# A change to a kernel

A Trainium2 kernel in raw Bass. Each change is traced through the code before it is run; then its result is given, and at the end why.

## The inputs

From the reference program:

~~~python
kernel_name = 'mk_prb_d1_jaxref_r8_16d3a0'
~~~

The reference program's inputs, by name, type and shape:

~~~text
L0_attn_u: float32 [16, 512, 128]
L0_attn_dt: float32 [64]
L0_attn_A: float32 [64]
L0_attn_Bmat: float32 [128, 64]
L0_attn_C: float32 [64, 128]
L0_attn_D: float32 [128]
L0_attn_norm_w: float32 [128]
L0_ffn_wqkv: float32 [2, 128, 1536]
L0_ffn_q_scale: float32 [2, 64]
L0_ffn_k_scale: float32 [2, 64]
L0_ffn_wo: float32 [2, 512, 128]
L0_ffn_ln_g: float32 [2, 128]
L0_ffn_ln_b: float32 [2, 128]
L0_ffn_w1: float32 [2, 128, 682]
L0_ffn_b1: float32 [2, 682]
L0_ffn_w2: float32 [2, 341, 128]
L0_ffn_b2: float32 [2, 128]
~~~

## The kernel

This version passes the check below. Parts that the changes do not touch are left out, as marked.

~~~python
from contextlib import ExitStack
import numpy as np
import concourse.bass as bass
from concourse import mybir
F32 = mybir.dt.float32
F32R = mybir.dt.float32r
BF16 = mybir.dt.bfloat16
ALU = mybir.AluOpType
ACT = mybir.ActivationFunctionType
AX = mybir.AxisListType
P = 128
NB = 16
SEQ = 512
D = 128
TILES = SEQ // P
HEADS = 8
PAIRS = HEADS // 2
DH = 64
WIN = 64
INNER = HEADS * DH
HID = D * 4 * 2 // 3
LAYERS = 2
S = 64
HB = 3
HM = -(-HID // HB)
HROWS = [min(HM, HID - HM * j) for j in range(HB)]
QK_SCALE = 8.0
MASKED = -1e30
STEPS = LAYERS * NB
# ... lines 30 to 38 left out
    both = lambda a, b: np.concatenate([a, b], axis=-1)
# ... lines 40 to 44 left out
def masks():
    r, c = np.arange(P)[:, None], np.arange(P + WIN)[None, :]
    seen = (r <= c) & (c <= r + WIN)
    q_mask = np.stack([seen & (c >= WIN), seen], 1)
    k, q = np.arange(WIN)[:, None], np.arange(WIN)[None, :]
    own, before, none = k <= q, k >= q, np.zeros((WIN, WIN), bool)
    first = np.concatenate([np.concatenate([own, before], 1), np.concatenate([none, own], 1)], 0)
    later = np.concatenate([np.concatenate([own, before], 1), np.concatenate([before, own], 1)], 0)
    k_mask = np.stack([first, later], 1)
    add = lambda m: np.where(m, np.float32(0), np.float32(MASKED)).astype(np.float32)
    return add(q_mask), add(k_mask)
def selectors():
    sel = np.zeros((2 * HEADS, HEADS, P), np.float32)
    for h in range(HEADS):
        row = 4 * (h % 2) + h // 2
        sel[row, h] = sel[HEADS + row, h] = -1.0
    return sel
def wait(eng, sem, value):
    if not (isinstance(value, int) and value <= 0):
        eng.wait_ge(sem, value)
def build(nc, i, out, acc_dram):
    u_tok = i["u"].rearrange("b (t p) d -> b p t d", p=P)
    out_tok = out.rearrange("b (t p) d -> b p t d", p=P)
    acc_tok = acc_dram.rearrange("b (t p) d -> b p t d", p=P)
    with ExitStack() as ctx:
        def sb(name, shape, dt=F32):
            return ctx.enter_context(nc.sbuf_tensor(name, shape, dt))
        w = {
# ... lines 73 to 80 left out
            "wqkv_hi": sb("wqkv_hi", [P, LAYERS, 3 * INNER], F32R),
            "wqkv_lo": sb("wqkv_lo", [P, LAYERS, 3 * INNER], F32R),
            "w1_hi": sb("w1_hi", [P, LAYERS, 2 * HID], F32R),
            "w1_lo": sb("w1_lo", [P, LAYERS, 2 * HID], F32R),
            "wo_hi": sb("wo_hi", [P, LAYERS, PAIRS, D], F32R),
            "wo_lo": sb("wo_lo", [P, LAYERS, PAIRS, D], F32R),
            "w2": sb("w2", [HM, LAYERS, HB, D]),
            "b1": sb("b1", [HM, LAYERS, 2 * HB]),
            "b2": sb("b2", [P, LAYERS]),
            "xT": sb("xT", [P, NB * SEQ]),
        }
        with ExitStack() as first:
            first_pass(nc, first, i, u_tok, acc_tok, w)
        with ExitStack() as layers:
            layer_steps(nc, layers, acc_tok, out_tok, w)
LAG = 5
def first_pass(nc, ctx, i, u_tok, acc_tok, w):
    def sb(name, shape, dt=F32):
        return ctx.enter_context(nc.sbuf_tensor(name, shape, dt))
    def pb(name, shape, dt=F32):
        return ctx.enter_context(nc.psum_tensor(name, shape, dt))
    def sem(name):
        return ctx.enter_context(nc.semaphore(name))
    wqkv_raw = sb("wqkv_raw", [P, LAYERS, 3 * INNER])
    w1_raw = sb("w1_raw", [P, LAYERS, 2 * HID])
    wo_raw = sb("wo_raw", [P, LAYERS, PAIRS, D])
    w1_scaled = sb("w1_scaled", [P, LAYERS, 2 * HID])
    q_mask_raw = sb("q_mask_raw", [P, 2, P + WIN])
    k_mask_raw = sb("k_mask_raw", [P, 2, P])
    sel_raw = sb("sel_raw", [2 * HEADS, HEADS, P])
    rot_raw = sb("rot_raw", [P, 2, TILES, 2, DH])
    scales = sb("scales", [P, LAYERS, 2, DH])
    b1_raw = sb("b1_raw", [HM, LAYERS, 2 * HB])
# ... lines 114 to 125 left out
    var_eps = sb("var_eps", [P, 2, TILES])
    rstd = sb("rstd", [P, 2, TILES])
    xn = sb("xn", [P, 2, TILES, D])
    spare = sb("spare", [P, 1])
# ... lines 130 to 137 left out
    p_x = [pb(f"p_x{h}", [P, SEQ]) for h in range(2)]
    p_u = [pb(f"p_u{h}", [P, SEQ]) for h in range(2)]
    p_proj = [pb(f"p_proj{h}", [P, SEQ]) for h in range(2)]
    p_y = [pb(f"p_y{h}", [P, SEQ]) for h in range(2)]
    early_in, late_in, u_in = sem("early_in"), sem("late_in"), [sem(f"u_in{h}") for h in range(2)]
    set_up, ones_ready, col_done, sigm, expd, b_ready = sem("set_up"), sem("ones_ready"), sem("col_done"), sem("sigm"), sem("expd"), sem("b_ready")
    hi_split, wo_split, w1_ready, folded = sem("hi_split"), sem("wo_split"), sem("w1_ready"), sem("folded")
    u_stat, u_mv, u_var, u_rstd = sem("u_stat"), sem("u_mv"), sem("u_var"), sem("u_rstd")
    xn_ready, scaled_done, squares_done, sums_ready, rms_ready = (
        sem("xn_ready"), sem("scaled_done"), sem("squares_done"), sem("sums_ready"), sem("rms_ready"))
    un_ready, xn_turned, un_turned = sem("un_ready"), sem("xn_turned"), sem("un_turned")
    x_copied, un_copied, projected, driven = sem("x_copied"), sem("un_copied"), sem("projected"), sem("driven")
    scanned, y_done, acc_ready, acc_out = sem("scanned"), sem("y_done"), sem("acc_ready"), sem("acc_out")
# ... lines 151 to 154 left out
    late = [(rot_raw[:, 0], i["rot_cos"]), (rot_raw[:, 1], i["rot_sin"]),
            (q_mask_raw[:, :, :], i["q_mask"]), (k_mask_raw[:, :, :], i["k_mask"]), (sel_raw[:, :, :], i["sel"])]
    for l in range(LAYERS):
        late += [(scales[:, l, 0, :], i["q_scale"][l:l + 1, :].partition_broadcast(P)),
                 (scales[:, l, 1, :], i["k_scale"][l:l + 1, :].partition_broadcast(P)),
                 (ln_g[:, l:l + 1], vec(i["ln_g"][l])), (ln_b[:, l:l + 1], vec(i["ln_b"][l])),
                 (w["b2"][:, l:l + 1], vec(i["b2"][l])),
                 (wo_raw[:, l], i["wo"][l].rearrange("(c p) d -> p c d", p=P)),
                 (wqkv_raw[:, l], i["wqkv"][l]), (w1_raw[:, l], i["w1"][l])]
        for j in range(HB):
            late.append((w["w2"][0:HROWS[j], l, j], i["w2"][l, HM * j:HM * j + HROWS[j], :]))
            for a in range(2):
                at = a * HID + HM * j
                late.append((b1_raw[0:HROWS[j], l, HB * a + j:HB * a + j + 1], vec(i["b1"][l, at:at + HROWS[j]])))
    def iterations(eng, step, last, after_two=None, before_drain=None):
        for n in range(NB // 2):
            step(n, n % 2)
            if n == 1 and after_two:
                after_two()
        with eng.Fori(NB // 4, NB // 2) as p:
            for half in range(2):
                step(2 * p + half, half)
        for n in range(NB, NB + last + 1):
            step(n, n % 2)
            if n == NB and before_drain:
                before_drain()
    def there(b):
        return not isinstance(b, int) or 0 <= b < NB
    def scale_tables(eng, l):
        for t in range(TILES):
            eng.tensor_tensor(w["cos"][:, l, t], rot_raw[:, 0, t], scales[:, l], ALU.mult)
            for h in range(2):
                eng.tensor_tensor(w["sin"][:, l, t, :, 32 * h:32 * h + 32], rot_raw[:, 1, t, :, 32 * h:32 * h + 32],
                                  scales[:, l, :, 32 - 32 * h:64 - 32 * h], ALU.mult)
    def tile_of_u(b, t):
        return u[:, bass.ds(b * SEQ + t * D, D)]
# ... lines 191 to 193 left out
        def load(b, half):
            wait(sp, u_in[half], 16 * (b // 2))
            sp.dma_start(u[:, b * SEQ:(b + 1) * SEQ].rearrange("p (t d) -> p t d", t=TILES), u_tok[b]).then_inc(u_in[half], 16)
# ... lines 197 to 210 left out
    def _(pool):
        def step(n, half):
            if there(n - 1):
                b, h = n - 1, 1 - half
                pool.wait_ge(sums_ready, b + 1)
                wait(pool, un_ready, b - 1)
                nc.gpsimd.tensor_tensor(rms[:, h], sums_eps[:, h], w["minus_half"][:, 0:TILES], ALU.pow).then_inc(rms_ready, 1)
            if there(n):
                pool.wait_ge(u_var, n + 1)
                wait(pool, xn_ready, n - 1)
                nc.gpsimd.tensor_tensor(rstd[:, half], var_eps[:, half], w["minus_half"][:, 0:TILES], ALU.pow).then_inc(u_rstd, 1)
        def constants():
            pool.wait_ge(late_in, 16 * len(late))
            for l in range(LAYERS):
                nc.gpsimd.tensor_scalar(w1_scaled[:, l], w1_raw[:, l], ln_g[:, l:l + 1], None, ALU.mult).then_inc(w1_ready, 1)
            scale_tables(nc.gpsimd, 1)
            pool.wait_ge(wo_split, 1)
            nc.gpsimd.tensor_tensor(w["wo_lo"][:, :], wo_raw[:, :], w["wo_hi"][:, :].bitcast(F32), ALU.subtract)
            for l in range(LAYERS):
                pool.wait_ge(hi_split, 2 * l + 2)
                nc.gpsimd.tensor_tensor(w["w1_lo"][:, l], w1_scaled[:, l], w["w1_hi"][:, l].bitcast(F32), ALU.subtract)
        pool.memset(w["minus_half"][:, :], -0.5).then_inc(set_up, 1)
        pool.wait_ge(set_up, 1)
        iterations(pool, step, 0, before_drain=constants)
    @block.vector
# ... lines 236 to 238 left out
            def chained(instruction):
                instruction.then_inc(col_done, 1)
                count[0] += 1
                dve.wait_ge(col_done, count[0])
# ... lines 243 to 264 left out
        def step(n, half):
            if there(n - 4):
                b = n - 4
                dve.wait_ge(driven, b + 1)
                wait(dve, y_done, b - 1)
                nc.vector.tensor_tensor_scan(states[0:S, half], decay[:, :], drive[:, half], 0.0,
                                             ALU.mult, ALU.add).then_inc(scanned, 1)
            if there(n - 5):
                b = n - 5
                at = bass.ds(b * SEQ, SEQ)
                dve.wait_ge(y_done, b + 1)
                nc.vector.tensor_tensor(u[:, at], p_y[1 - half][:, :], u[:, at], ALU.add).then_inc(acc_ready, 1)
            if there(n):
                dve.wait_ge(u_in[half], 16 * (n // 2) + 16 if isinstance(n, int) else 8 * (n - half) + 16)
                for t in range(TILES):
                    last = nc.vector.bn_stats(stats[:, half, t], tile_of_u(n, t))
                last.then_inc(u_stat, 1)
            if there(n - 1):
                b, h = n - 1, 1 - half
                dve.wait_ge(u_rstd, b + 1)
                nc.vector.tensor_tensor(scaled[:, h], mv[:, h, :, 1], rstd[:, h], ALU.mult).then_inc(scaled_done, 1)
                wait(dve, un_ready, b - 1)
                for t in range(TILES):
                    last = nc.vector.tensor_scalar(xn[:, h, t], tile_of_u(b, t), mv[:, h, t, 0:1],
                                                   rstd[:, h, t:t + 1], ALU.subtract, ALU.mult)
                last.then_inc(xn_ready, 1)
                dve.wait_ge(scaled_done, b + 1)
                nc.vector.tensor_tensor(squares[:, h], scaled[:, h], rstd[:, h], ALU.mult).then_inc(squares_done, 1)
            if there(n):
                dve.wait_ge(u_stat, n + 1)
                nc.vector.memset(spare[:, :], 0.0)
                for t in range(TILES):
                    last = nc.vector.bn_aggr(mv[:, half, t], stats[:, half, t])
                last.then_inc(u_mv, 1)
            if there(n - 1):
                dve.wait_ge(squares_done, n)
                nc.vector.tensor_scalar(sums_eps[:, 1 - half], squares[:, 1 - half], 1e-6, None, ALU.add).then_inc(sums_ready, 1)
            if there(n):
                dve.wait_ge(u_mv, n + 1)
                nc.vector.tensor_scalar(var_eps[:, half], mv[:, half, :, 1], 1e-5, None, ALU.add).then_inc(u_var, 1)
        def constants():
            dve.wait_ge(late_in, 16 * len(late))
            nc.vector.tensor_copy(w["ident_b"][:, :], w["ident"][:, :])
            nc.vector.tensor_copy(w["q_mask"][:, :, :], q_mask_raw[:, :, :])
            nc.vector.tensor_copy(w["k_mask"][:, :, :], k_mask_raw[:, :, :])
            nc.vector.tensor_copy(w["sel"][:, :, :], sel_raw[:, :, :])
            scale_tables(nc.vector, 0)
            for l in range(LAYERS):
                dve.wait_ge(hi_split, 2 * l + 1)
                nc.vector.tensor_tensor(w["wqkv_lo"][:, l], wqkv_raw[:, l], w["wqkv_hi"][:, l].bitcast(F32), ALU.subtract)
# ... lines 315 to 321 left out
                    nc.vector.tensor_tensor(w["b1"][0:HROWS[j], l, at:at + 1], p_x[0][0:HROWS[j], 6 * l + at:6 * l + at + 1],
                                            b1_raw[0:HROWS[j], l, at:at + 1], ALU.add)
    @block.scalar
    def _(act):
# ... lines 326 to 329 left out
        def step(n, half):
            if there(n - 2):
                b = n - 2
                act.wait_ge(rms_ready, b + 1)
                act.wait_ge(xn_ready, b + 1)
                wait(act, un_turned, b - 1)
                for t in range(TILES):
                    last = nc.scalar.activation(un[:, half, t], xn[:, half, t], ACT.Copy, scale=rms[:, half, t:t + 1])
                last.then_inc(un_ready, 1)
            if there(n - 3):
                b, h = n - 3, 1 - half
                act.wait_ge(projected, b + 1)
                wait(act, scanned, b - 1)
                nc.scalar.activation(drive[:, h], p_proj[h][0:S, :], ACT.Copy, scale=col[:, 2:3]).then_inc(driven, 1)
            if there(n - 1):
                b, h = n - 1, 1 - half
                act.wait_ge(xn_turned, b + 1)
                nc.scalar.copy(w["xT"][:, bass.ds(b * SEQ, SEQ)], p_x[h][:, :]).then_inc(x_copied, 1)
            if there(n - 2):
                b = n - 2
                act.wait_ge(un_turned, b + 1)
                wait(act, projected, b - 1)
                nc.scalar.copy(unT[:, half], p_u[half][:, :]).then_inc(un_copied, 1)
            if there(n - 5):
                b = n - 5
                act.wait_ge(acc_ready, b + 1)
                act.dma_start(acc_tok[b], u[:, bass.ds(b * SEQ, SEQ)].rearrange("p (t d) -> p t d", t=TILES)).then_inc(acc_out, 16)
        def constants():
            act.wait_ge(late_in, 16 * len(late))
            nc.scalar.copy(w["wo_hi"][:, :], wo_raw[:, :]).then_inc(wo_split, 1)
            for l in range(LAYERS):
                nc.scalar.copy(w["wqkv_hi"][:, l], wqkv_raw[:, l]).then_inc(hi_split, 1)
                act.wait_ge(w1_ready, l + 1)
                nc.scalar.copy(w["w1_hi"][:, l], w1_scaled[:, l]).then_inc(hi_split, 1)
        iterations(act, step, LAG, before_drain=constants)
        act.wait_ge(acc_out, 16 * NB)
    @block.tensor
    def _(pe):
        def step(n, half):
            if there(n - 4):
                b = n - 4
                pe.wait_ge(scanned, b + 1)
                wait(pe, acc_ready, b - 1)
                for t in range(TILES):
                    last = nc.tensor.matmul(p_y[half][:, t * P:(t + 1) * P], states[:, half, t * P:(t + 1) * P], c_d[:, :],
                                            start=True, stop=True)
                last.then_inc(y_done, 1)
            if there(n - 3):
                b, h = n - 3, 1 - half
                if isinstance(b, int) and b == 0:
                    pe.wait_ge(b_ready, 1)
                pe.wait_ge(un_copied, b + 1)
                wait(pe, driven, b - 1)
                nc.tensor.matmul(p_proj[h][0:S, :], b_mat[:, :], unT[:, h], start=True, stop=True).then_inc(projected, 1)
            if there(n - 1):
                b, h = n - 1, 1 - half
                pe.wait_ge(xn_ready, b + 1)
                wait(pe, x_copied, b - 1)
                for t in range(TILES):
                    last = nc.tensor.transpose(p_x[h][:, t * P:(t + 1) * P], xn[:, h, t], w["ident"][:, :])
                last.then_inc(xn_turned, 1)
            if there(n - 2):
                b = n - 2
                pe.wait_ge(un_ready, b + 1)
                wait(pe, un_copied, b - 1)
                for t in range(TILES):
                    last = nc.tensor.transpose(p_u[half][:, t * P:(t + 1) * P], un[:, half, t], w["ident"][:, :])
                last.then_inc(un_turned, 1)
# ... lines 398 to 402 left out
        for l in range(LAYERS):
            for j in range(HB):
                for a in range(2):
                    at = a * HID + HM * j
                    last = nc.tensor.matmul(p_x[0][0:HROWS[j], 6 * l + HB * a + j:6 * l + HB * a + j + 1],
                                            w1_raw[:, l, at:at + HROWS[j]], ln_b[:, l:l + 1], start=True, stop=True)
        last.then_inc(folded, 1)
def layer_steps(nc, ctx, acc_tok, out_tok, w):
    def sb(name, shape, dt=F32):
        return ctx.enter_context(nc.sbuf_tensor(name, shape, dt))
    def pb(name, shape, dt=F32):
        return ctx.enter_context(nc.psum_tensor(name, shape, dt))
    def sem(name):
        return ctx.enter_context(nc.semaphore(name))
# ... lines 417 to 438 left out
    oT = sb("oT", [P, 2, PAIRS, P])
    oT_hi = sb("oT_hi", [P, PAIRS, SEQ], F32R)
    oT_lo = sb("oT_lo", [P, PAIRS, SEQ], F32R)
    x1 = sb("x1", [P, SEQ])
    h2 = sb("h2", [P, SEQ + 1])
    stats = sb("stats_f", [P, TILES, 6])
    spare = sb("spare_f", [P, 1])
    mv = sb("mv_f", [P, TILES, 2])
    var_eps = sb("var_eps_f", [P, TILES])
    rs = sb("rs", [P, TILES])
    h2_tok = sb("h2_tok", [P, TILES, P])
    hn = sb("hn", [P, TILES, P])
    hn_hi = sb("hn_hi", [P, SEQ], F32R)
    hn_lo = sb("hn_lo", [P, SEQ], F32R)
    gate = sb("gate", [HM, HB, SEQ])
    gated = sb("gated", [HM, HB, SEQ])
    x2 = sb("x2", [P, SEQ])
    acc = sb("acc", [P, SEQ])
    p_qk = pb("p_qk", [P, 2, INNER])
    p_v = pb("p_v", [P, 512])
    p_t = pb("p_t", [P, 512])
    p_bank = {bank: pb(f"p_bank{bank}", [P, 512])[:, :] for bank in (4, 5, 6)}
    p_query = [p_bank[bank][:, 0:2 * (P + WIN)] for bank in (4, 5, 6, 4)]
# ... lines 462 to 474 left out
    pv_done, den_ready, o_ready, o_turned, oT_ready = sem("pv_done"), sem("den_ready"), sem("o_ready"), sem("o_turned"), sem("oT_ready")
    o_hi_ready, o_lo_ready, h2_late_ready = sem("o_hi_ready"), sem("o_lo_ready"), sem("h2_late_ready")
    wo_done, x1_ready, h2_ready, h2_turned, h2_copied = sem("wo_done"), sem("x1_ready"), sem("h2_ready"), sem("h2_turned"), sem("h2_copied")
    stat_done, mv_done, var_ready, rs_ready = sem("stat_done"), sem("mv_done"), sem("var_ready"), sem("rs_ready")
    hn_ready, hn_turned, hn_hi_ready, hn_lo_ready = sem("hn_ready"), sem("hn_turned"), sem("hn_hi_ready"), sem("hn_lo_ready")
    gate_done, up_done, gelu_ready, gated_ready = sem("gate_done"), sem("up_done"), sem("gelu_ready"), sem("gated_ready")
    w2_done, x2_ready, x2_turned, ffn_done = sem("w2_done"), sem("x2_ready"), sem("x2_turned"), sem("ffn_done")
    acc_in, result_ready, out_stored = sem("acc_in"), sem("result_ready"), sem("out_stored")
    def run(eng, step):
        step(0, 0, None, None)
        step(1, 0, 0, None)
        with eng.Fori(2, NB) as s:
            step(s, 0, 0, 0)
        step(NB, 1, 0, 0)
        step(NB + 1, 1, 1, 0)
        with eng.Fori(NB + 2, STEPS) as s:
            step(s, 1, 1, 1)
        step(STEPS, None, 1, 1)
        step(STEPS + 1, None, None, 1)
    def slots(s, layer, before, tail):
        new, old = layer is not None, before is not None
        for t in range(TILES):
            yield (t, 4 * s + t, new, (new if t >= 2 else old), (new if t >= 3 else old),
                   old and t == 3, tail is not None and t < 3)
# ... lines 499 to 501 left out
        def step(s, layer, before, tail):
            for t, n, new, scored, weighed, begun, ended in slots(s, layer, before, tail):
                if new:
                    sp.wait_ge(v_copied, n + 1)
                    sp.dma_start(v_mix[0:WIN, t, :, 0:DH], v_own[0:WIN, t, :, 0:DH]).then_inc(v_mixed[t], 16)
                    if t < TILES - 1:
                        wait(sp, pv_done, 2 * (n - 3) + 2)
                        sp.dma_start(v_mix[WIN:P, t + 1, :, 0:DH], v_own[WIN:P, t, :, 0:DH]).then_inc(v_mixed[t], 16)
                if tail == 1 and t == 3 and not (isinstance(s, int) and s == STEPS + 1):
                    b = s - NB - 1
                    sp.wait_ge(out_stored, 16 * b)
                    sp.dma_start(acc[:, :].rearrange("p (t d) -> p t d", t=TILES), acc_tok[b]).then_inc(acc_in, 16)
        sp.dma_start(acc[:, :].rearrange("p (t d) -> p t d", t=TILES), acc_tok[0]).then_inc(acc_in, 16)
        run(sp, step)
    @block.gpsimd
    def _(pool):
        def rest_of_o(r, v):
            at = slice(P * v, P * (v + 1))
            pool.wait_ge(o_hi_ready, r + 1)
            nc.gpsimd.tensor_tensor(oT_lo[:, :, at], oT[:, v % 2], oT_hi[:, :, at].bitcast(F32), ALU.subtract).then_inc(o_lo_ready, 1)
        def step(s, layer, before, tail):
            for t, n, new, scored, weighed, begun, ended in slots(s, layer, before, tail):
                if ended and t == 0:
                    pool.wait_ge(var_ready, s - 1)
                    nc.gpsimd.tensor_tensor(rs[:, :], var_eps[:, :], w["minus_half"][:, 0:TILES], ALU.pow).then_inc(rs_ready, 1)
                if weighed and not begun:
                    rest_of_o(n - 3, (t - 3) % TILES)
                if new:
                    pool.wait_ge(ss_ready, n + 1)
                    wait(pool, qkn_ready, n)
                    nc.gpsimd.tensor_tensor(rn[:, :], ss_clip[:, :], w["minus_half"][:, :], ALU.pow).then_inc(rn_ready, 1)
                    pool.wait_ge(rot_done, 2 * n + 2)
                    wait(pool, k_turned, n - 1)
                    nc.gpsimd.tensor_tensor(qk_n[:, t % 2].rearrange("p h d -> p (h d)"),
                                            rot_a[:, :, :, :].rearrange("p a h d -> p (a h d)"),
                                            rot_b[:, :, :, :].rearrange("p a h d -> p (a h d)"), ALU.add).then_inc(added, 1)
                    pool.wait_ge(rn_ready, n + 1)
                    pool.wait_ge(added, n + 1)
                    nc.gpsimd.tensor_tensor(qk_n[:, t % 2], qk_n[:, t % 2],
                                            rn[:, :].unsqueeze(2).to_broadcast([P, 2 * HEADS, DH]), ALU.mult).then_inc(qkn_ready, 1)
                if weighed and begun:
                    rest_of_o(n - 3, 0)
        run(pool, step)
    @block.scalar
    def _(act):
        def split_rounded(s):
            at = (s % NB) * SEQ
            wait(act, qk_done, 8 * s)
            nc.scalar.copy(h_hi[0:WIN, :], xT[0:WIN, bass.ds(at, SEQ)])
            nc.scalar.copy(h_hi[WIN:P, 1:SEQ], xT[WIN:P, bass.ds(at, SEQ - 1)]).then_inc(h_hi_ready, 1)
        def copy_o(r, v):
            act.wait_ge(o_turned, r + 1)
            wait(act, o_lo_ready, r - 1)
            nc.scalar.copy(oT[:, v % 2], p_t[:, :].rearrange("p (j c) -> p j c", j=PAIRS)).then_inc(oT_ready, 1)
        def round_o(r, v):
            act.wait_ge(oT_ready, r + 1)
            nc.scalar.copy(oT_hi[:, :, P * v:P * (v + 1)], oT[:, v % 2]).then_inc(o_hi_ready, 1)
        def square(n, part):
            act.wait_ge(qk_done, 2 * n + part + 1)
            nc.scalar.activation(sq[:, HEADS * part:HEADS * (part + 1), :].rearrange("p h d -> p (h d)"),
                                 p_qk[:, part, :], ACT.Square).then_inc(sq_done, 1)
        def gelu(k, layer, j):
            r = HROWS[j]
            act.wait_ge(gate_done, HB * (k - 1) + j + 1)
            nc.scalar.activation(gate[0:r, j], p_v[0:r, :], ACT.Gelu,
                                 bias=w["b1"][0:r, layer, HB + j:HB + j + 1]).then_inc(gelu_ready, 1)
        def exp(m, g):
            act.wait_ge(st_done, 2 * m + g + 1)
            wait(act, pv_done, 2 * m + g - 1)
            nc.scalar.activation(probs[g][:, :, :, :].rearrange("p j w q -> p (j w q)"),
                                 p_st[g].rearrange("p j q -> p (j q)"), ACT.Exp, scale=QK_SCALE).then_inc(p_ready, 1)
        def step(s, layer, before, tail):
            for t, n, new, scored, weighed, begun, ended in slots(s, layer, before, tail):
                m, u = n - 2, (t - 2) % TILES
                if scored:
                    act.wait_ge(k_turned, m + 1)
                    tile = slice(WIN + P * u, WIN + P * (u + 1))
                    k_blocks = p_bank[4].rearrange("p (j c) -> p j c", j=PAIRS)
                    nc.scalar.copy(kT_hi[:, :, tile], k_blocks)
                    nc.scalar.copy(kT[:, :, tile], k_blocks).then_inc(kT_ready, 1)
                if new:
                    act.wait_ge(v_done, n + 1)
                    nc.scalar.copy(v_own[:, t, :, 0:DH], p_v[:, :].rearrange("p (h d) -> p h d", h=HEADS)).then_inc(v_copied, 1)
                if ended and t == 1:
                    gelu(s - 1, tail, 0)
                if ended and t == 2:
                    gelu(s - 1, tail, 2)
                if weighed and not begun and ended and t >= 1:
                    copy_o(n - 3, (t - 3) % TILES)
                if new:
                    wait(act, ss_ready, n)
                    square(n, 0)
                if weighed and not begun and not (ended and t >= 1):
                    copy_o(n - 3, (t - 3) % TILES)
                if new:
                    square(n, 1)
                if weighed and not begun:
                    round_o(n - 3, (t - 3) % TILES)
                if new and t == 3 and not (isinstance(s, int) and s + 1 == STEPS):
                    split_rounded(s + 1)
                if begun:
                    act.wait_ge(x1_ready, s)
                    nc.scalar.copy(h2[0:WIN, 0:SEQ], x1[0:WIN, :]).then_inc(h2_ready, 1)
                    if weighed:
                        copy_o(n - 3, 0)
                elif ended and t == 1:
                    gelu(s - 1, tail, 1)
                if scored:
                    exp(m, 0)
                if begun:
                    act.wait_ge(h2_turned, s)
                    nc.scalar.copy(h2_tok[:, :, :].rearrange("p t d -> p (t d)"), p_v[:, :]).then_inc(h2_copied, 1)
                    if weighed:
                        round_o(n - 3, 0)
                if scored:
                    exp(m, 1)
                if ended and t == 0:
                    act.wait_ge(hn_turned, s - 1)
                    nc.scalar.copy(hn_hi[:, :], p_bank[6]).then_inc(hn_hi_ready, 1)
                if tail == 1 and t == 3:
                    b = s - NB - 2
                    act.wait_ge(result_ready, b + 1)
                    act.dma_start(out_tok[b], acc[:, :].rearrange("p (t d) -> p t d", t=TILES)).then_inc(out_stored, 16)
# ... lines 625 to 629 left out
    def _(dve):
        def split_rest(s):
            at = (s % NB) * SEQ
            dve.wait_ge(h_hi_ready, s + 1)
            nc.vector.tensor_tensor(h_lo[0:WIN, :], xT[0:WIN, bass.ds(at, SEQ)], h_hi[0:WIN, :].bitcast(F32), ALU.subtract)
            nc.vector.tensor_tensor(h_lo[WIN:P, 1:SEQ], xT[WIN:P, bass.ds(at, SEQ - 1)],
                                    h_hi[WIN:P, 1:SEQ].bitcast(F32), ALU.subtract).then_inc(h_lo_ready, 1)
        def weighed_mean(m, g):
            dve.wait_ge(pv_done, 2 * m + g + 1)
            nc.vector.reciprocal(rden[:, g, :], p_oh[:, :, DH]).then_inc(den_ready, 1)
            dve.wait_ge(den_ready, 2 * m + g + 1)
            wait(dve, o_turned, m)
            nc.vector.tensor_tensor(o_tok[:, :, g, :], p_oh[:, :, 0:DH],
                                    rden[:, g, :].unsqueeze(2).to_broadcast([P, PAIRS, DH]), ALU.mult).then_inc(o_ready, 1)
        def maxima(m, unit):
            g, b = unit // 2, unit % 2
            dve.wait_ge(s_done, 4 * m + unit + 1)
            nc.vector.tensor_reduce(mx[:, g, 2 * b:2 * b + 2],
                                    p_query[unit].rearrange("p (b c) -> p b c", b=2), AX.X, ALU.max).then_inc(max_done, 1)
        def rotate(layer, t, n, part):
            dve.wait_ge(sq_done, 2 * n + part + 1)
            heads = p_qk[:, part, :].rearrange("p (h d) -> p h d", h=HEADS)
            for half in range(2):
                to, other = slice(32 * half, 32 * half + 32), slice(32 - 32 * half, 64 - 32 * half)
                nc.vector.tensor_tensor(rot_b[:, part, :, to], heads[:, :, other],
                                        w["sin"][:, layer, t, part, to].unsqueeze(1).to_broadcast([P, HEADS, 32]), ALU.mult)
            nc.vector.tensor_tensor(rot_a[:, part], heads, w["cos"][:, layer, t, part].unsqueeze(1).to_broadcast([P, HEADS, DH]),
                                    ALU.mult).then_inc(rot_done, 1)
        def gated_values(k, layer, j):
            r = HROWS[j]
            dve.wait_ge(up_done, HB * (k - 1) + j + 1)
            dve.wait_ge(gelu_ready, HB * (k - 1) + j + 1)
            nc.vector.scalar_tensor_tensor(gated[0:r, j], p_t[0:r, :], w["b1"][0:r, layer, j:j + 1], gate[0:r, j],
                                           ALU.add, ALU.mult).then_inc(gated_ready, 1)
        def step(s, layer, before, tail):
            for t, n, new, scored, weighed, begun, ended in slots(s, layer, before, tail):
                m = n - 2
                if scored:
                    dve.wait_ge(q_turned, m + 1)
                    nc.vector.tensor_copy(qT[:, :, :].rearrange("p j c -> p (j c)"), p_t[:, :]).then_inc(qT_ready, 1)
                    dve.wait_ge(qT_ready, m + 1)
                    nc.vector.tensor_copy(qT_hi[:, :, :], qT[:, :, :]).then_inc(q_hi_ready, 1)
                if weighed:
                    weighed_mean(n - 3, 0)
                if tail is not None and t == 1:
                    dve.wait_ge(hn_hi_ready, s - 1)
                    nc.vector.tensor_tensor(hn_lo[:, :], p_bank[6], hn_hi[:, :].bitcast(F32), ALU.subtract).then_inc(hn_lo_ready, 1)
                if tail == 1 and t == 3:
                    b = s - NB - 2
                    dve.wait_ge(x2_turned, b + 1)
                    dve.wait_ge(acc_in, 16 * (b + 1))
                    nc.vector.tensor_tensor(acc[:, :], p_bank[6], acc[:, :], ALU.add).then_inc(result_ready, 1)
                if scored:
                    for unit in range(3):
# ... lines 684 to 686 left out
                if scored:
# ... lines 688 to 690 left out
                    nc.vector.tensor_copy(mx_b[:, 0, :], mx[:, :, :].rearrange("p g j -> p (g j)")).then_inc(mx_hi, 1)
                    dve.wait_ge(mx_hi, m + 1)
                    nc.vector.tensor_tensor(mx_b[:, 1, :], mx[:, :, :].rearrange("p g j -> p (g j)"), mx_b[:, 0, :],
                                            ALU.subtract).then_inc(mx_ready, 1)
                if ended and t == 0:
                    dve.wait_ge(stat_done, s - 1)
                    nc.vector.memset(spare[:, :], 0.0)
                    for c in range(TILES):
                        last = nc.vector.bn_aggr(mv[:, c], stats[:, c])
                    last.then_inc(mv_done, 1)
                    dve.wait_ge(mv_done, s - 1)
                    nc.vector.tensor_scalar(var_eps[:, :], mv[:, :, 1], 1e-5, None, ALU.add).then_inc(var_ready, 1)
                if scored:
                    dve.wait_ge(mx_turned, m + 1)
# ... lines 705 to 722 left out
                if begun:
                    x_at = bass.ds((s - 1 - NB * before) * SEQ, SEQ)
                    dve.wait_ge(wo_done, s)
                    nc.vector.tensor_tensor(x1[:, :], p_v[:, :], xT[:, x_at], ALU.add).then_inc(x1_ready, 1)
                if new:
                    dve.wait_ge(ss_sum, n + 1)
                    wait(dve, rn_ready, n)
                    nc.vector.tensor_scalar(ss_clip[:, :], ss[:, :], 1e-24, None, ALU.max).then_inc(ss_ready, 1)
                if begun:
                    dve.wait_ge(x1_ready, s)
                    wait(dve, h2_turned, s - 1)
                    nc.vector.tensor_copy(h2[WIN:P, 1:SEQ + 1], x1[WIN:P, :]).then_inc(h2_late_ready, 1)
                if new:
                    rotate(layer, t, n, 1)
# ... lines 737 to 745 left out
                if ended and t == 2:
                    dve.wait_ge(w2_done, s - 1)
                    if tail == 0:
                        nc.vector.scalar_tensor_tensor(xT[:, bass.ds((s - 2) * SEQ, SEQ)], p_v[:, :], w["b2"][:, 0:1], x1[:, :],
                                                       ALU.add, ALU.add).then_inc(ffn_done, 1)
                    else:
                        b = s - NB - 2
                        nc.vector.scalar_tensor_tensor(x2[:, :], p_v[:, :], w["b2"][:, 1:2], x1[:, :],
                                                       ALU.add, ALU.add).then_inc(x2_ready, 1)
        nc.vector.memset(kT[:, :, 0:WIN], 0.0).then_inc(zeroed, 1)
        nc.vector.memset(kT_hi[:, :, 0:WIN].bitcast(F32), 0.0).then_inc(zeroed, 1)
        nc.vector.memset(v_own[:, :, :, DH:DH + 1], 1.0).then_inc(zeroed, 1)
        nc.vector.memset(v_mix[:, :, :, DH:DH + 1], 1.0).then_inc(zeroed, 1)
        nc.vector.memset(v_mix[WIN:P, 0, :, 0:DH], 0.0).then_inc(zeroed, 1)
# ... lines 760 to 765 left out
    def _(pe):
        def project(s, layer, t, n, parts):
            tok = slice(P * t, P * (t + 1))
            for part in parts:
                dst = [p_qk[:, 0, :], p_qk[:, 1, :], p_v[:, :]][part]
                cols = slice(INNER * part, INNER * (part + 1))
                nc.tensor.matmul(dst, h_hi[:, tok], w["wqkv_lo"][:, layer, cols], start=True, stop=False)
                nc.tensor.matmul(dst, h_lo[:, tok], w["wqkv_hi"][:, layer, cols], start=False, stop=False)
                last = nc.tensor.matmul(dst, h_hi[:, tok], w["wqkv_hi"][:, layer, cols], start=False, stop=True)
            return last
        def project_q(s, layer, t, n):
            wait(pe, rot_done, 2 * n - 1)
            project(s, layer, t, n, (0,)).then_inc(qk_done, 1)
        def project_k(s, layer, t, n):
            wait(pe, rot_done, 2 * n)
            project(s, layer, t, n, (1,)).then_inc(qk_done, 1)
# ... lines 782 to 795 left out
        def wait_tail_read(s, tail):
            if tail == 0:
                pe.wait_ge(ffn_done, s - 1)
            else:
                pe.wait_ge(x2_ready, s - NB - 1)
# ... lines 801 to 837 left out
        def scores_by_key(m, u, g):
            rows = slice(DH * g, DH * (g + 1))
            if g == 0:
                pe.wait_ge(mxT_ready, m + 1)
            dst = p_st[g]
            nc.tensor.matmul(dst, w["ident_b"][:, :], w["k_mask"][:, min(u, 1), :].unsqueeze(1).to_broadcast([P, PAIRS, P]),
                             start=True, stop=False, skip_group_check=True)
            for j in range(PAIRS):
                nc.tensor.matmul(dst[:, j, :], w["sel"][:, 2 * j + g, :], mxT[:, :], start=False, stop=False, skip_group_check=True)
            even, before, odd = WIN + P * u, P * u, 2 * WIN + P * u
            for j in range(PAIRS):
                nc.tensor.matmul(dst[0:WIN, j, :], kT[rows, j, even:even + WIN], qT[rows, j, :],
                                 start=False, stop=True, skip_group_check=True)
                nc.tensor.matmul(dst[WIN:P, j, 0:WIN], kT[rows, j, before:before + WIN], qT[rows, j, 0:WIN],
                                 start=False, stop=True, skip_group_check=True)
                last = nc.tensor.matmul(dst[WIN:P, j, WIN:P], kT[rows, j, odd:odd + WIN], qT[rows, j, WIN:P],
                                        start=False, stop=True, skip_group_check=True)
            last.then_inc(st_done, 1)
        def weigh(s, m, u, g):
            if g == 0:
                pe.wait_ge(v_mixed[u], (32 if u < TILES - 1 else 16) * (s + 1 if u == 0 else s))
            pe.wait_ge(p_ready, 2 * m + g + 1)
            wait(pe, o_ready, 2 * m + g)
            for j in range(PAIRS):
                for win, v in ((0, v_mix), (1, v_own)):
                    last = nc.tensor.matmul(p_oh[WIN * win:WIN * (win + 1), j, :], probs[g][:, j, win, :], v[:, u, 2 * j + g, :],
                                            start=True, stop=True, skip_group_check=True)
            last.then_inc(pv_done, 1)
        def hidden(k, layer, j, a):
            r = HROWS[j]
            dst, done = (p_v, gate_done) if a else (p_t, up_done)
            at = a * HID + HM * j
            cols = slice(at, at + r)
            nc.tensor.matmul(dst[0:r, :], w["w1_lo"][:, layer, cols], hn_hi[:, :], start=True, stop=False)
            nc.tensor.matmul(dst[0:r, :], w["w1_hi"][:, layer, cols], hn_lo[:, :], start=False, stop=False)
            nc.tensor.matmul(dst[0:r, :], w["w1_hi"][:, layer, cols], hn_hi[:, :], start=False, stop=True).then_inc(done, 1)
        def turn(dst, src, done):
            for c in range(TILES):
                last = nc.tensor.transpose(dst[:, P * c:P * (c + 1)], src(c), w["ident"][:, :])
            last.then_inc(done, 1)
        def step(s, layer, before, tail):
            for t, n, new, scored, weighed, begun, ended in slots(s, layer, before, tail):
# ... lines 880 to 909 left out
                if ended and t >= 1:
                    if weighed:
                        pe.wait_ge(oT_ready, n - 2)
                    elif t == 2:
                        pe.wait_ge(gated_ready, HB * (k - 1) + 2)
                    hidden(k, tail, 0 if t == 1 else 2, 0)
                if begun:
# ... lines 917 to 936 left out
                if ended and t == 1:
                    pe.wait_ge(gelu_ready, HB * (k - 1) + 1)
                    hidden(k, tail, 1, 1)
                    pe.wait_ge(gated_ready, HB * (k - 1) + 1)
                    hidden(k, tail, 1, 0)
                if ended and t == 2:
                    pe.wait_ge(gated_ready, HB * k)
                    for j in range(HB):
                        last = nc.tensor.matmul(p_v[:, :], w["w2"][0:HROWS[j], tail, j, :], gated[0:HROWS[j], j],
                                                start=(j == 0), stop=(j == HB - 1))
                    last.then_inc(w2_done, 1)
                if scored:
                    scores_by_key(n - 2, u, 1)
                if ended and t == 0:
                    pe.wait_ge(hn_ready, k)
                    if scored:
                        pe.wait_ge(p_ready, 2 * (n - 2) + 1)
                    turn(p_bank[6], lambda c: hn[:, c], hn_turned)
                if ended and t == 2 and tail == 1:
                    pe.wait_ge(x2_ready, s - NB - 1)
                    if scored:
                        pe.wait_ge(p_ready, 2 * (n - 2) + 1)
                    turn(p_bank[6], lambda c: x2[:, P * c:P * (c + 1)], x2_turned)
        def turn_maxima(n, weighed):
            if weighed:
                pe.wait_ge(o_ready, 2 * (n - 3) + 2)
            pe.wait_ge(mx_ready, n - 1)
            nc.tensor.transpose(p_mx, mx_b[:, :, :].rearrange("p a h -> p (a h)"), w["ident_b"][:, :]).then_inc(mx_turned, 1)
        def turn_o(n, scored):
            pe.wait_ge(o_ready, 2 * (n - 3) + 2)
            if scored:
                pe.wait_ge(qT_ready, n - 1)
            wait(pe, oT_ready, n - 3)
            turn(p_t, lambda c: o_tok[:, c, :, :].rearrange("p g d -> p (g d)"), o_turned)
        run(pe, step)
_INPUTS = {"u": "L0_attn_u", "dt": "L0_attn_dt", "A": "L0_attn_A", "Bmat": "L0_attn_Bmat", "C": "L0_attn_C",
# ... lines 973 to 975 left out
def kernel(**inputs):
# ... lines 977 to 984 left out
    aps = {name: nc.dram_tensor(f"in_{name}", a.shape, F32, kind="ExternalInput").ap() for name, a in arrays.items()}
    out = nc.dram_tensor("out", (NB, SEQ, D), F32, kind="ExternalOutput").ap()
    acc = nc.dram_tensor("first_sums", (NB, SEQ, D), F32, kind="Internal").ap()
# ... lines 988 to 991 left out
~~~

## The check

Each version is built for the chip and then run in the instruction-level simulator with its race detector on. The run must end, and the outputs must be finite and agree with the reference within bounds. A version can fail by a data race, a semaphore race, a deadlock, NaN or inf, wrong values, a read of memory that it has not written, or a refusal by the build. The simulator fills memory that was never written with NaN and refuses most reads of bytes that still belong to an earlier tile.

## Change 1, to the kernel above

~~~diff
--- before.py
+++ after.py
@@ -84,7 +84,8 @@
             "w1_lo": sb("w1_lo", [P, LAYERS, 2 * HID], F32R),
             "wo_hi": sb("wo_hi", [P, LAYERS, PAIRS, D], F32R),
             "wo_lo": sb("wo_lo", [P, LAYERS, PAIRS, D], F32R),
-            "w2": sb("w2", [HM, LAYERS, HB, D]),
+            "w2_hi": sb("w2_hi", [HM, LAYERS, HB, D], F32R),
+            "w2_lo": sb("w2_lo", [HM, LAYERS, HB, D], F32R),
             "b1": sb("b1", [HM, LAYERS, 2 * HB]),
             "b2": sb("b2", [P, LAYERS]),
             "xT": sb("xT", [P, NB * SEQ]),
@@ -104,6 +105,7 @@
     wqkv_raw = sb("wqkv_raw", [P, LAYERS, 3 * INNER])
     w1_raw = sb("w1_raw", [P, LAYERS, 2 * HID])
     wo_raw = sb("wo_raw", [P, LAYERS, PAIRS, D])
+    w2_raw = sb("w2_raw", [HM, LAYERS, HB, D])
     w1_scaled = sb("w1_scaled", [P, LAYERS, 2 * HID])
     q_mask_raw = sb("q_mask_raw", [P, 2, P + WIN])
     k_mask_raw = sb("k_mask_raw", [P, 2, P])
@@ -141,7 +143,7 @@
     p_y = [pb(f"p_y{h}", [P, SEQ]) for h in range(2)]
     early_in, late_in, u_in = sem("early_in"), sem("late_in"), [sem(f"u_in{h}") for h in range(2)]
     set_up, ones_ready, col_done, sigm, expd, b_ready = sem("set_up"), sem("ones_ready"), sem("col_done"), sem("sigm"), sem("expd"), sem("b_ready")
-    hi_split, wo_split, w1_ready, folded = sem("hi_split"), sem("wo_split"), sem("w1_ready"), sem("folded")
+    hi_split, wo_split, w2_split, w1_ready, folded = sem("hi_split"), sem("wo_split"), sem("w2_split"), sem("w1_ready"), sem("folded")
     u_stat, u_mv, u_var, u_rstd = sem("u_stat"), sem("u_mv"), sem("u_var"), sem("u_rstd")
     xn_ready, scaled_done, squares_done, sums_ready, rms_ready = (
         sem("xn_ready"), sem("scaled_done"), sem("squares_done"), sem("sums_ready"), sem("rms_ready"))
@@ -162,7 +164,7 @@
                  (wo_raw[:, l], i["wo"][l].rearrange("(c p) d -> p c d", p=P)),
                  (wqkv_raw[:, l], i["wqkv"][l]), (w1_raw[:, l], i["w1"][l])]
         for j in range(HB):
-            late.append((w["w2"][0:HROWS[j], l, j], i["w2"][l, HM * j:HM * j + HROWS[j], :]))
+            late.append((w2_raw[0:HROWS[j], l, j], i["w2"][l, HM * j:HM * j + HROWS[j], :]))
             for a in range(2):
                 at = a * HID + HM * j
                 late.append((b1_raw[0:HROWS[j], l, HB * a + j:HB * a + j + 1], vec(i["b1"][l, at:at + HROWS[j]])))
@@ -226,6 +228,10 @@
             scale_tables(nc.gpsimd, 1)
             pool.wait_ge(wo_split, 1)
             nc.gpsimd.tensor_tensor(w["wo_lo"][:, :], wo_raw[:, :], w["wo_hi"][:, :].bitcast(F32), ALU.subtract)
+            pool.wait_ge(w2_split, HB)
+            for j in range(HB):
+                rows = slice(0, HROWS[j])
+                nc.gpsimd.tensor_tensor(w["w2_lo"][rows, :, j], w2_raw[rows, :, j], w["w2_hi"][rows, :, j].bitcast(F32), ALU.subtract)
             for l in range(LAYERS):
                 pool.wait_ge(hi_split, 2 * l + 2)
                 nc.gpsimd.tensor_tensor(w["w1_lo"][:, l], w1_scaled[:, l], w["w1_hi"][:, l].bitcast(F32), ALU.subtract)
@@ -357,6 +363,8 @@
         def constants():
             act.wait_ge(late_in, 16 * len(late))
             nc.scalar.copy(w["wo_hi"][:, :], wo_raw[:, :]).then_inc(wo_split, 1)
+            for j in range(HB):
+                nc.scalar.copy(w["w2_hi"][0:HROWS[j], :, j], w2_raw[0:HROWS[j], :, j]).then_inc(w2_split, 1)
             for l in range(LAYERS):
                 nc.scalar.copy(w["wqkv_hi"][:, l], wqkv_raw[:, l]).then_inc(hi_split, 1)
                 act.wait_ge(w1_ready, l + 1)
@@ -442,7 +450,6 @@
     x1 = sb("x1", [P, SEQ])
     h2 = sb("h2", [P, SEQ + 1])
     stats = sb("stats_f", [P, TILES, 6])
-    spare = sb("spare_f", [P, 1])
     mv = sb("mv_f", [P, TILES, 2])
     var_eps = sb("var_eps_f", [P, TILES])
     rs = sb("rs", [P, TILES])
@@ -450,9 +457,12 @@
     hn = sb("hn", [P, TILES, P])
     hn_hi = sb("hn_hi", [P, SEQ], F32R)
     hn_lo = sb("hn_lo", [P, SEQ], F32R)
-    gate = sb("gate", [HM, HB, SEQ])
-    gated = sb("gated", [HM, HB, SEQ])
-    x2 = sb("x2", [P, SEQ])
+    gate = [h2_tok[0:HM, :, :].rearrange("p t d -> p (t d)"), hn[0:HM, :, :].rearrange("p t d -> p (t d)")]
+    gated = sb("gated", [HM, 2, SEQ])
+    g_hi = sb("g_hi", [HM, 2, SEQ], F32R)
+    g_lo = sb("g_lo", [HM, 2, SEQ], F32R)
+    gated_hi = [g_hi[:, 0], g_hi[:, 1], hn_hi[0:HM, :]]
+    gated_lo = [g_lo[:, 0], g_lo[:, 1], hn_lo[0:HM, :]]
     acc = sb("acc", [P, SEQ])
     p_qk = pb("p_qk", [P, 2, INNER])
     p_v = pb("p_v", [P, 512])
@@ -478,6 +488,7 @@
     stat_done, mv_done, var_ready, rs_ready = sem("stat_done"), sem("mv_done"), sem("var_ready"), sem("rs_ready")
     hn_ready, hn_turned, hn_hi_ready, hn_lo_ready = sem("hn_ready"), sem("hn_turned"), sem("hn_hi_ready"), sem("hn_lo_ready")
     gate_done, up_done, gelu_ready, gated_ready = sem("gate_done"), sem("up_done"), sem("gelu_ready"), sem("gated_ready")
+    gated_hi_ready, gated_lo_ready = sem("gated_hi_ready"), sem("gated_lo_ready")
     w2_done, x2_ready, x2_turned, ffn_done = sem("w2_done"), sem("x2_ready"), sem("x2_turned"), sem("ffn_done")
     acc_in, result_ready, out_stored = sem("acc_in"), sem("result_ready"), sem("out_stored")
     def run(eng, step):
@@ -519,6 +530,11 @@
             at = slice(P * v, P * (v + 1))
             pool.wait_ge(o_hi_ready, r + 1)
             nc.gpsimd.tensor_tensor(oT_lo[:, :, at], oT[:, v % 2], oT_hi[:, :, at].bitcast(F32), ALU.subtract).then_inc(o_lo_ready, 1)
+        def rest_of_gated(k, j):
+            r = HROWS[j]
+            pool.wait_ge(gated_hi_ready, HB * (k - 1) + j + 1)
+            nc.gpsimd.tensor_tensor(gated_lo[j][0:r], gated[0:r, j % 2], gated_hi[j][0:r].bitcast(F32),
+                                    ALU.subtract).then_inc(gated_lo_ready, 1)
         def step(s, layer, before, tail):
             for t, n, new, scored, weighed, begun, ended in slots(s, layer, before, tail):
                 if ended and t == 0:
@@ -530,6 +546,10 @@
                     pool.wait_ge(ss_ready, n + 1)
                     wait(pool, qkn_ready, n)
                     nc.gpsimd.tensor_tensor(rn[:, :], ss_clip[:, :], w["minus_half"][:, :], ALU.pow).then_inc(rn_ready, 1)
+                if ended and t == 2:
+                    rest_of_gated(s - 1, 1)
+                    rest_of_gated(s - 1, 2)
+                if new:
                     pool.wait_ge(rot_done, 2 * n + 2)
                     wait(pool, k_turned, n - 1)
                     nc.gpsimd.tensor_tensor(qk_n[:, t % 2].rearrange("p h d -> p (h d)"),
@@ -539,6 +559,8 @@
                     pool.wait_ge(added, n + 1)
                     nc.gpsimd.tensor_tensor(qk_n[:, t % 2], qk_n[:, t % 2],
                                             rn[:, :].unsqueeze(2).to_broadcast([P, 2 * HEADS, DH]), ALU.mult).then_inc(qkn_ready, 1)
+                if ended and t == 1:
+                    rest_of_gated(s - 1, 0)
                 if weighed and begun:
                     rest_of_o(n - 3, 0)
         run(pool, step)
@@ -563,8 +585,13 @@
         def gelu(k, layer, j):
             r = HROWS[j]
             act.wait_ge(gate_done, HB * (k - 1) + j + 1)
-            nc.scalar.activation(gate[0:r, j], p_v[0:r, :], ACT.Gelu,
+            nc.scalar.activation(gate[j % 2][0:r], p_v[0:r, :], ACT.Gelu,
                                  bias=w["b1"][0:r, layer, HB + j:HB + j + 1]).then_inc(gelu_ready, 1)
+        def round_gated(k, j):
+            r = HROWS[j]
+            act.wait_ge(gated_ready, HB * (k - 1) + j + 1)
+            wait(act, w2_done, k - 1)
+            nc.scalar.copy(gated_hi[j][0:r], gated[0:r, j % 2]).then_inc(gated_hi_ready, 1)
         def exp(m, g):
             act.wait_ge(st_done, 2 * m + g + 1)
             wait(act, pv_done, 2 * m + g - 1)
@@ -586,6 +613,7 @@
                     gelu(s - 1, tail, 0)
                 if ended and t == 2:
                     gelu(s - 1, tail, 2)
+                    round_gated(s - 1, 1)
                 if weighed and not begun and ended and t >= 1:
                     copy_o(n - 3, (t - 3) % TILES)
                 if new:
@@ -597,6 +625,10 @@
                     square(n, 1)
                 if weighed and not begun:
                     round_o(n - 3, (t - 3) % TILES)
+                if ended and t == 1:
+                    round_gated(s - 1, 0)
+                if ended and t == 2:
+                    round_gated(s - 1, 2)
                 if new and t == 3 and not (isinstance(s, int) and s + 1 == STEPS):
                     split_rounded(s + 1)
                 if begun:
@@ -659,7 +691,9 @@
             r = HROWS[j]
             dve.wait_ge(up_done, HB * (k - 1) + j + 1)
             dve.wait_ge(gelu_ready, HB * (k - 1) + j + 1)
-            nc.vector.scalar_tensor_tensor(gated[0:r, j], p_t[0:r, :], w["b1"][0:r, layer, j:j + 1], gate[0:r, j],
+            if j == 2:
+                dve.wait_ge(gated_lo_ready, HB * (k - 1) + 1)
+            nc.vector.scalar_tensor_tensor(gated[0:r, j % 2], p_t[0:r, :], w["b1"][0:r, layer, j:j + 1], gate[j % 2][0:r],
                                            ALU.add, ALU.mult).then_inc(gated_ready, 1)
         def step(s, layer, before, tail):
             for t, n, new, scored, weighed, begun, ended in slots(s, layer, before, tail):
@@ -694,7 +728,7 @@
                                             ALU.subtract).then_inc(mx_ready, 1)
                 if ended and t == 0:
                     dve.wait_ge(stat_done, s - 1)
-                    nc.vector.memset(spare[:, :], 0.0)
+                    nc.vector.memset(var_eps[:, 0:1], 0.0)
                     for c in range(TILES):
                         last = nc.vector.bn_aggr(mv[:, c], stats[:, c])
                     last.then_inc(mv_done, 1)
@@ -750,7 +784,7 @@
                                                        ALU.add, ALU.add).then_inc(ffn_done, 1)
                     else:
                         b = s - NB - 2
-                        nc.vector.scalar_tensor_tensor(x2[:, :], p_v[:, :], w["b2"][:, 1:2], x1[:, :],
+                        nc.vector.scalar_tensor_tensor(x1[:, :], p_v[:, :], w["b2"][:, 1:2], x1[:, :],
                                                        ALU.add, ALU.add).then_inc(x2_ready, 1)
         nc.vector.memset(kT[:, :, 0:WIN], 0.0).then_inc(zeroed, 1)
         nc.vector.memset(kT_hi[:, :, 0:WIN].bitcast(F32), 0.0).then_inc(zeroed, 1)
@@ -940,10 +974,13 @@
                     pe.wait_ge(gated_ready, HB * (k - 1) + 1)
                     hidden(k, tail, 1, 0)
                 if ended and t == 2:
-                    pe.wait_ge(gated_ready, HB * k)
                     for j in range(HB):
-                        last = nc.tensor.matmul(p_v[:, :], w["w2"][0:HROWS[j], tail, j, :], gated[0:HROWS[j], j],
-                                                start=(j == 0), stop=(j == HB - 1))
+                        r = slice(0, HROWS[j])
+                        pe.wait_ge(gated_lo_ready, HB * (k - 1) + j + 1)
+                        nc.tensor.matmul(p_v[:, :], w["w2_hi"][r, tail, j, :], gated_lo[j][r], start=(j == 0), stop=False)
+                        nc.tensor.matmul(p_v[:, :], w["w2_lo"][r, tail, j, :], gated_hi[j][r], start=False, stop=False)
+                        last = nc.tensor.matmul(p_v[:, :], w["w2_hi"][r, tail, j, :], gated_hi[j][r],
+                                                start=False, stop=(j == HB - 1))
                     last.then_inc(w2_done, 1)
                 if scored:
                     scores_by_key(n - 2, u, 1)
@@ -956,7 +993,7 @@
                     pe.wait_ge(x2_ready, s - NB - 1)
                     if scored:
                         pe.wait_ge(p_ready, 2 * (n - 2) + 1)
-                    turn(p_bank[6], lambda c: x2[:, P * c:P * (c + 1)], x2_turned)
+                    turn(p_bank[6], lambda c: x1[:, P * c:P * (c + 1)], x2_turned)
         def turn_maxima(n, weighed):
             if weighed:
                 pe.wait_ge(o_ready, 2 * (n - 3) + 2)
~~~

### Trace

1. The diff, in order.
- Persistent `w2` becomes `w2_hi` and `w2_lo` (F32R, [114, 2, 3, 128]).
- `w2_raw` is added to the first pass and is the new target of the w2 loads. Semaphore `w2_split` is added.
- Pool `constants` computes `w2_lo`; ACT `constants` copies `w2_hi`.
- Layer part: `spare` and `x2` go. `gate` becomes two views, of `h2_tok` and `hn`. `gated` shrinks to two slots. `g_hi` and `g_lo` are added, and the third hi/lo pair is `hn_hi`/`hn_lo`.
- New semaphores are `gated_hi_ready` and `gated_lo_ready`. New helpers are `rest_of_gated` (Pool) and `round_gated` (ACT).
- `gated_values` uses `j % 2` and has one added wait.
- The DVE memset moves to `var_eps[:, 0:1]`; the final sum goes into `x1`; the w2 product becomes nine F32R matmuls.

2. First pass. HID is 341, HM 114, and HROWS is 114, 114, 113. The loads fill `w2_raw[0:HROWS[j], l, j]` for both layers, and their count in `late` is unchanged. ACT waits `16 * len(late)`, then copies three blocks, each `.then_inc(w2_split, 1)`. Pool waits `w2_split` for HB = 3 before reading hi. Row 113 of j = 2 is never written, and every access, the matmuls' included, stops at HROWS[j].

3. Can the constants now deadlock? Pool issues both `w1_ready` increments before its `wo_split` and `w2_split` waits. ACT issues `wo_hi`, then the three w2 copies, then waits `w1_ready`. Pool's later waits on `hi_split` (2 and 4) are met by ACT with nothing further from Pool. No cycle.

4. Operands. Pool reads and writes SBUF only. The new matmuls have stationary [r, 128] and moving [r, 512], both F32R, into one full bank, `p_v`. `gated_hi` is written by an ACT copy to F32R and `gated_lo` by a Pool subtract to F32R, the same forms as `oT_hi`/`oT_lo`. All start at partition 0. In the accumulation, `start` is true only on j = 0's first matmul and `stop` only on j = 2's third.

5. Does gelu overwrite `h2_tok` while it is still needed? `gelu(k, 0)` waits `gate_done` 3(k-1)+1. That hidden product reads `hn_hi`, which ACT copied after `hn_turned`, which follows `hn_ready`; the normalisation has consumed `h2_tok` by then. `gelu(k, 1)` writes `hn` after `gate_done` 3(k-1)+2, and PE's turn of `hn` is earlier still.

6. `gelu(k, 2)` reuses the `h2_tok` view. Has `gated_values(k, 0)` read it? PE at t = 1 executes `pe.wait_ge(gated_ready, HB * (k - 1) + 1)` before `hidden(k, tail, 1, 0)`. Gate j = 2's issue line is unprinted, but by p_v use it follows gelu 1; if it sits in slot 2 that wait precedes it on PE's queue. ACT itself also ran `round_gated(s - 1, 0)`, waiting the same count, in slot 1, before `gelu(s - 1, tail, 2)` in slot 2. That ACT wait closes it whatever the PE line.

7. The next writers of the views. ACT refills `h2_tok` at t = 3, and in slot 2 ACT waited `gated_ready` 3k inside `round_gated(s - 1, 2)`, so DVE's last read is complete. The writing line of `hn` is left out; gate 1's reader finished before `gated_ready` 3(k-1)+2, long ahead of the next `hn_ready`.

8. `gated` slot 0 holds j = 0, then j = 2. DVE's new wait `gated_lo_ready >= 3(k-1)+1` means Pool has read slot 0, and Pool ran after `gated_hi_ready`, so ACT has read it too. In the next k, j = 0 overwrites j = 2: PE waited `gated_lo_ready` 3k before the last w2 matmuls and DVE waited `w2_done` after them. For k = 1 the counts run 1, 2, 3; for k = 2 they run 4, 5, 6. Each counter has one producing engine, in j order.

9. `hn_hi` and `hn_lo` as the third pair. `round_gated(k, 2)` waits `gated_ready` 3k, which needs the third `up_done`, hence the end of every hidden product reading them; the Trainium skill states that matmuls complete in program order. DVE's `hn_lo` subtract is older. Next step, ACT rewrites `hn_hi` after `hn_turned`, whose transposes stand behind the w2 matmuls on PE. The full 128 partitions are rewritten, so no leftover reaches the next projection. `g_hi` is guarded by `wait(act, w2_done, k - 1)`; at s = 2 that is zero.

10. Deadlock in slot t = 1? ACT's `round_gated(0)` stands after `copy_o`, both squares and `round_o`, ahead of gelu 1 and the exps. `gated_values(0)` needs `up_done`, from `hidden(k, tail, 0, 0)`, which waits only `oT_ready`, already given by `copy_o`. DVE's printed lines ahead of it do not need this slot's exps. PE's `hidden(k, tail, 1, 1)` needs gelu 0, which ACT issued earlier. The call sites of `gated_values` fall in the left-out part of DVE's `step`.

11. Slot t = 2. `round_gated(1)` comes before ACT's `copy_o`. Could `gated_ready` 2 depend on this slot's `copy_o`? Its inputs are gelu 1 and `hidden(1, 0)`, both issued in slot 1. The q turn of slot 2 also reuses `p_t`, so DVE must consume that product before its first wait of slot 2. `round_gated(2)` comes after `copy_o`, the squares and `round_o`, everything `hidden(2, 0)` and DVE's rotation ask of ACT.

12. Pool in slot 2 holds `rest_of_gated(1)` and `(2)` between `rn_ready` and the wait on `rot_done`. Does DVE need this slot's add before `gated_values(2)`? `ss_clip` waits `rn_ready` n, the earlier tile. PE's w2 waits follow `hidden(2, 0)`, and exp 1 needs `scores_by_key(1)`, after w2; ACT reaches exp only after `round_gated(2)`. Order: hidden 2, DVE, ACT, Pool, PE. Acyclic.

13. The ends. At s = 2, k = 1. At s = STEPS and STEPS + 1 the calls hang on `ended`, not `new`, in all four engines. At STEPS + 1 PE's `elif t == 2` wait on `gated_ready` is met from slot 1.

14. `x1` as final sum. DVE's output equals its own input elementwise. Readers of the old `x1` (the h2 copies) precede `h2_turned`, hence `w2_done`. PE turns `x1` after `x2_ready`. The next write of `x1`, at t = 3, stands behind `dve.wait_ge(x2_turned, b + 1)` on DVE.

15. `var_eps` memset. Pool's prior read precedes `rs_ready`, which the hn computation needs (its line is left out). The later full write follows `mv_done` on the same engine, so the zero never reaches Pool.

16. Space. Persistent +3072 B; first pass a further +3072. Layer part: -6144 (gate), -2048 (gated), -2048 (x2), -4, +8192, so -2052 and net +1020 B per partition. Lines 417 to 438 and part of the dictionary are left out, so no total can be formed; the layer part is clearly large.

17. Weighing. No fault was found in ordering, counts or operands. The riskiest new access is round 2's write to `hn_hi`, closed by `act.wait_ge(gated_ready, HB * (k - 1) + j + 1)`. What remains is the unformed space total and the unseen DVE call sites. The forecast is a pass.

Verdict before the run: it passes the check (chance of passing: 81 in 100).

### Result

The version failed with a data race.

~~~text
PsumBankConflict: PSUM bank conflict (core 0): Activation READ(p_v) and the earlier PE WRITE(p_v) both use PSUM bank 2, partitions 0-31, and nothing orders them: the earlier instruction is PE instruction #12530 and engine Activation is only synchronized with PE instructions through #12524.
Prior Instruction I-7388 :  PE Matmult out=[dt.float32@p_v_set:[[512, 128], [1, 512]]] in=[dt.float32r@g_hi_set:[[1024, 114], [1, 512]], dt.float32r@w2_hi_set+384:[[768, 114], [1, 128]]] start_tensor_calc=False stop_tensor_calc=False tile_size=(128, 128) tile_position=(0, 0) 
Current Instruction I-2663 : ACT Activation wait:S[gate_done]>=96 out=[dt.float32@h2_tok_set:[[512, 113], [1, 512]]] in=[dt.float32@p_v_set:[[512, 113], [1, 512]], dt.float32@b1_set+11:[[12, 113], [1, 1]], 1, 0] func=ActivationFunctionType.Gelu  update:S[gelu_ready]++1
~~~

## Trying a fix

The message sets ACT's gelu, waiting `gate_done`>=96, against PE's write #12530 to `p_v`. The gelu has 113 rows and bias `b1_set+11`: j = 2, layer 1, k = 32, so s = 33. The PE matmul takes `g_hi` at 0 and `w2_hi_set+384`: layer 1, j = 0. Change 1 replaced `pe.wait_ge(gated_ready, HB * k)` with per-j waits. The first, `gated_lo_ready` >= 94, follows only gelu 0, yet its product overwrites the whole `p_v` bank, which still holds gate 2 for gelu 2. `hidden(k, tail, 2, 0)` adds at most a wait for `gated_ready` 95. At s = 33 no new tile's work stands between. PE must wait for the third gelu before the first w2 product; `gelu_ready` >= 3k is that read's own count, one wait covering all nine.

~~~diff
--- before.py
+++ after.py
@@ -975,4 +975,5 @@
                     hidden(k, tail, 1, 0)
                 if ended and t == 2:
+                    pe.wait_ge(gelu_ready, HB * k)
                     for j in range(HB):
                         r = slice(0, HROWS[j])
~~~

For k = 32 PE now waits `gelu_ready` 96, whose increment comes with the end of the conflicting read, so every w2 write follows it. No cycle arises: ACT's gelu 2 needs `gate_done` 96, issued earlier on PE, and precedes both slot 2 `round_gated` calls. The removed wait also required gelu 2, so the demand on ACT is no stronger. No space changes. The remaining risk is a later fault hidden in the last slots or in the value bounds. Chance of passing: 90 in 100.

The patched version passed the check.

The run confirms that one wait cures the reported conflict and that the check finds no second fault behind it; the patched version was not run on a chip. Nothing of the split is undone. Given up is only an overlap that the shared bank forbids: the j = 0 products beside gelu 2. The forecast's "issued earlier on PE" for the j = 2 gate product rests on left-out lines. The printed code shows no other place to mend.

## Why change 1 failed

The rule, from the Trainium skill's PSUM page: two engines must not use one bank and quadrant unordered. Before the change, the third `gated_ready` implied gelu 2 through DVE. In earlier steps `weighed` holds at t = 2, and PE's `oT_ready` wait follows a `copy_o` issued after gelu 2. A chip could be harmed: such a pair raises an error, and the Gelu could read overwritten sums. Not run on a chip.

The trace in hindsight. No step listed what the removed `pe.wait_ge(gated_ready, HB * k)` had ordered. Step 4 only notes that the product goes "into one full bank, `p_v`"; no step asks who last read that bank before the w2 products. Step 12 treats the new `gated_lo_ready` waits as a deadlock question only. Step 13 looked at the failing step and quoted the right line ("PE's `elif t == 2` wait on `gated_ready` is met from slot 1"), but did not see that this count leaves gelu 2 unordered. Step 17's "No fault was found in ordering" is therefore false as a verdict, and its list of what remains leaves the fault out.

The printed code was enough to raise the question, though PE's lines 880 to 909 and 917 to 936 are left out: `gelu` reads `p_v[0:r, :]` for j = 2, the first w2 matmul writes `p_v`, and the printed wait in front of it names j = 0. Running `slots` at STEPS + 1 gives `weighed` false at t = 2, removing the only other order that is printed.

Step 10's claim that `hidden(k, tail, 0, 0)` waits `oT_ready` also does not hold there: with `weighed` false at t = 1 it waits on neither branch. Step 11 leans on a q turn in slot 2; DVE waits for one only under `scored`, which is false at t = 2 in the last two steps.

To carry over. When one wait on a last count is split into per-block waits, list the accesses, PSUM reads among them, that the old count had completed, and check them against what each block now touches, in every step, the drain steps included, where neighbouring waits drop out.
